# A change to a kernel

A Trainium2 kernel in raw Bass. Each change is traced through the code before it is run; then its result is given, and at the end why.

## The inputs

From the reference program:

~~~python
kernel_name = 'mk_gnn_resnorm_d2_gnn_r8_6564ee'
_drawn_inputs = setup_inputs
def setup_inputs(seed: int=0):
    np.random.seed(seed)
    _w = jnp.asarray
    def _rec_inputs():
        import jax
        import jax.numpy as jnp
        _gk = jax.random.key(seed)
        x = -0.000202 + 1 * jax.random.normal(jax.random.fold_in(_gk, 1), (12500, 256), jnp.float32)
        src = jax.random.randint(jax.random.fold_in(_gk, 2), (200000,), 0, 12500, jnp.int32)
        dst = jax.random.randint(jax.random.fold_in(_gk, 3), (200000,), 0, 12500, jnp.int32)
        _o = jnp.argsort(dst, stable=True)
        src = src[_o]
        dst = dst[_o]
        return (x, src, dst)
    x, src, dst = _rec_inputs()
    def _L0_gnn_setup():
        import jax, jax.numpy as jnp
        import numpy as np
        N_NODES = 3125
        N_EDGES = 50000
        D = 256
        key = jax.random.key(seed)
        k1, k2, k3, k4, k5 = jax.random.split(key, 5)
        feat = jax.random.normal(k1, (N_NODES, D), dtype=jnp.float32)
        src = jax.random.randint(k2, (N_EDGES,), 0, N_NODES, dtype=jnp.int32)
        dst = jax.random.randint(k3, (N_EDGES,), 0, N_NODES, dtype=jnp.int32)
        a = float(np.sqrt(6.0 / (D + D)))
        W1 = jax.random.uniform(k4, (D, D), minval=-a, maxval=a, dtype=jnp.float32)
        W2 = jax.random.uniform(k5, (D, D), minval=-a, maxval=a, dtype=jnp.float32)
        b = jnp.zeros((D,), dtype=jnp.float32)
        return {'feat': feat, 'W1': W1, 'W2': W2, 'b': b, 'src': src, 'dst': dst}
    _L0_gnn_all = _L0_gnn_setup()
    _L0_gnn_in = {k: v for k, v in _L0_gnn_all.items() if k in ('W1', 'W2', 'b')}
    del _L0_gnn_all
    def _L1_gnn_setup():
        import jax, jax.numpy as jnp
        import numpy as np
        N_NODES = 12500
        N_EDGES = 200000
        IN_DIM = 256
        OUT_DIM = 256
        key = jax.random.key(seed)
        k1, k2, k3 = jax.random.split(key, 3)
        x = jax.random.normal(k1, (N_NODES, IN_DIM), dtype=jnp.float32)
        limit = 0.1 * np.sqrt(6.0 / (IN_DIM + OUT_DIM))
        W = jax.random.uniform(k2, (OUT_DIM, IN_DIM), dtype=jnp.float32, minval=-limit, maxval=limit)
        b = jnp.zeros((OUT_DIM,), dtype=jnp.float32)
        edge_index = jax.random.randint(k3, (2, N_EDGES), 0, N_NODES, dtype=jnp.int64)
        return {'x': x, 'W': W, 'b': b, 'edge_index': edge_index}
    _L1_gnn_all = _L1_gnn_setup()
    _L1_gnn_in = {k: v for k, v in _L1_gnn_all.items() if k in ('W', 'b')}
    del _L1_gnn_all
    return {'x': x, 'src': src, 'dst': dst, 'L0_gnn_W1': _L0_gnn_in['W1'], 'L0_gnn_W2': _L0_gnn_in['W2'], 'L0_gnn_b': _L0_gnn_in['b'], 'L1_gnn_W': _L1_gnn_in['W'], 'L1_gnn_b': _L1_gnn_in['b']}
def setup_inputs(seed=0):
    import zlib
    import numpy as np
    out = dict(_drawn_inputs(seed))
    spreads = {'L0_gnn_b': (0.0, 0.8), 'L1_gnn_b': (0.0, 0.1)}
    factors = {'L0_gnn_W2': 3.893}
    for name, (base, spread) in spreads.items():
        noise = np.random.default_rng([zlib.crc32(name.encode()), seed]).standard_normal(out[name].shape)
        drawn = base * np.exp(spread * noise) if base else spread * noise
        out[name] = jnp.asarray(drawn.astype(out[name].dtype))
    for name, factor in factors.items():
        out[name] = (out[name] * factor).astype(out[name].dtype)
    return out
~~~

## The kernel

This version passes the check below. Parts that the changes do not touch are left out, as marked.

~~~python
import concourse.bass as bass
from concourse import mybir
from contextlib import ExitStack
F32, BF16, I32 = mybir.dt.float32, mybir.dt.bfloat16, mybir.dt.int32
ALU = mybir.AluOpType
ACT = mybir.ActivationFunctionType
AX = mybir.AxisListType
P = 128
D = 256
KF = D // P
NODES = 12500
EDGES = 200000
NW = -(-NODES // P)
NPAD = NW * P
LAST_ROWS = NODES - (NW - 1) * P
ROUNDS = NW // 2
U = 32
TILES = ROUNDS * U
GT = 8
GR = U // GT
GROUPS = TILES // GT
DW = D + 1
PITCH = 264
ACC_W = NW + 1
BLOCKS = -(-TILES // P)
FULL_TILES = EDGES // P
LAST_EDGES = EDGES - FULL_TILES * P
LAST_BLOCK_TILES = TILES - (BLOCKS - 1) * P
PAD_SRC = NPAD - 1
PAD_DST = NODES
HB = 16
SB = 4
STEP_BATCHES = 112
STEP_TILES = STEP_BATCHES * SB
SRC_BATCHES = (TILES - STEP_TILES) // HB
HI = NW
GPB = P // GT
LAST_K = 1
FIND_K = 0
FIND_U = 8
TURN_U = 20
MIX_U = 24
AHEAD = 3
HOTS = 4
SUMS = 2
QT = U // 4
FINAL = -(-EDGES // P) - (ROUNDS - 1) * U
X_CHUNKS = [(w, w + 7) for w in range(0, NW, 7)]
KEPT = 6
KEPT_ROUNDS = ROUNDS - 2
KEPT_TILES = KEPT * KEPT_ROUNDS
UNIT = 3
KEPT_UNITS = KEPT_TILES // UNIT
UNITS = U * PITCH // (UNIT * D)
X_EVERY = 4
BASES_AT = 78
NAT_AT = NW * D - 4 * BLOCKS * P
KE = KEPT * P
DUMP = NPAD
LOOP_FIRST, LOOP_END = 2, ROUNDS - 1
def gnn(nc, x, src, dst, w1, w2, b0, wl, b1, out):
    table = [nc.dram_tensor("scaled_x", (NPAD, D), F32, kind="Internal").ap(),
             nc.dram_tensor("x1", (NPAD, D), F32, kind="Internal").ap()]
    kept = nc.dram_tensor("kept_rows", (KEPT_ROUNDS, P, KEPT * D), F32, kind="Internal").ap()
    base_dram = nc.dram_tensor("group_bases", (BLOCKS * GPB,), I32, kind="Internal").ap()
    sums_dram = [nc.dram_tensor(f"sums{n}", (NPAD + P, DW), F32, kind="Internal").ap() for n in range(2)]
    with ExitStack() as ctx:
        def sb(name, shape, dt=F32):
            return ctx.enter_context(nc.sbuf_tensor(name, shape, dt))
        def sem(name):
            return ctx.enter_context(nc.semaphore(name))
        big = sb("big", [P, ACC_W * DW])
        acc = big[:, :].rearrange("p (w f) -> p w f", w=ACC_W)
        x_all = big[:, 0:NW * D].rearrange("p (w f) -> p w f", w=NW)
        ring = sb("ring", [P, U, PITCH])
        ring_flat = ring[:, :, :].rearrange("p u f -> p (u f)")
        early = [ring_flat[:, n * UNIT * D:(n + 1) * UNIT * D] for n in range(UNITS)]
        staging = big[:, NAT_AT:NW * D]
        nat = [staging[:, n * BLOCKS * P:(n + 1) * BLOCKS * P] for n in range(2)]
# ... lines 80 to 111 left out
        floor_i = sb("floor_i", [BLOCKS, GPB], I32)
        floor_late = sb("floor_late", [BLOCKS, GPB // GR, GR - LAST_K - 1], I32)
        floor_f = sb("floor_f", [BLOCKS, GPB])
        gmin_i = sb("gmin_i", [BLOCKS, GPB], I32)
# ... lines 116 to 121 left out
        r = sb("r", [P, NW])
        r_kept = sb("r_kept", [P, KEPT * (KEPT_ROUNDS + 1)])
        root = sb("root", [P, NW])
        columns = sb("columns", [P, P])
# ... lines 126 to 129 left out
        b1_s = sb("b1_s", [P, D])
        x_t = [sb(f"x_t{n}", [P, D]) for n in range(2)]
        a_t = [sb(f"a_t{n}", [P, 2, KF, P]) for n in range(2)]
        out_t = [sb(f"out_t{n}", [P, D]) for n in range(2)]
        sums_space = sb("sums_space", [P, KEPT * NW])
        sums_t = sums_space[:, 0:2 * DW].rearrange("p (s f) -> p s f", s=2)
        block_hot = sums_space[:, :].rearrange("p (b t n) -> p b t n", b=2, t=UNIT)
        wl_s = [a_t[n][:, 0, :, :] for n in range(2)]
        e = [sb(f"e{n}", [P, D]) for n in range(2)]
        step_rows = [e[n][:, 0:HI] for n in range(2)]
        scal = sb("scal", [P, 8])
        pair = [scal[:, 2 * n:2 * n + 2] for n in range(4)]
        stats = sb("stats", [P, 2, 6])
        mv = sb("mv", [P, 2, 2])
        banks = ctx.enter_context(nc.psum_tensor("banks", [P, 8, 512], F32))
        def group_sum(buf):
            return banks[:, buf, 0:DW]
        hist = banks[:, 4, 0:HI]
        step_sums = banks[:, 3, 0:HI]
        turned = [banks[:, 4 + s, :] for s in range(2)]
        project = [banks[:, 6, s * D:(s + 1) * D] for s in range(2)]
        found = banks[:, 2:4, 0:UNIT * NW].rearrange("p b (t n) -> p b t n", t=UNIT)
        lane_row = banks[:, 7, 0:P]
        consts_made = sem("consts_made")
        edges_loaded = [sem(f"edges_loaded{n}") for n in range(2)]
        edges_padded = sem("edges_padded")
        weights_loaded = sem("weights_loaded")
        x_loaded = sem("x_loaded")
        x_padded = sem("x_padded")
        edges_float = sem("edges_float")
        edges_turned = sem("edges_turned")
        edges_in_cols = sem("edges_in_cols")
        bounds_made = sem("bounds_made")
        bounds_turned = sem("bounds_turned")
        bounds_read = sem("bounds_read")
        bad_counted = sem("bad_counted")
        bad_summed = sem("bad_summed")
        bases_made = sem("bases_made")
        bases_stored = sem("bases_stored")
        bases_loaded = sem("bases_loaded")
        bases_float = sem("bases_float")
        bases_spread = sem("bases_spread")
        flag_made = sem("flag_made")
# ... lines 173 to 191 left out
        places_found = sem("places_found")
        r_kept_made = sem("r_kept_made")
        ring_ones = sem("ring_ones")
        x_scaled_act = sem("x_scaled_act")
# ... lines 196 to 233 left out
        def group_no(layer, i, k):
            return layer * GROUPS + i * GR + k
        def node_no(layer, m):
            return layer * ROUNDS + m
        @block.sync
        def _(sp):
            for s in range(2):
                sp.sem_inc(stored[s], 16)
            sp.dma_start(first_src[:, :], src[U * P:U * P + KE].rearrange("(t p) -> p t", p=P),
                         allow_slow_non_contiguous=True).then_inc(first_in, 16)
            sp.wait_ge(edges_padded, 1)
            for n, edges in enumerate((src, dst)):
# ... lines 246 to 251 left out
                sp.dma_start(v[FULL_TILES - whole:FULL_TILES - whole + 1, BLOCKS - 1, 0:LAST_EDGES],
                             edges[FULL_TILES * P:EDGES].rearrange("(p e) -> p e", p=1)).then_inc(edges_loaded[n], 16)
            def load_x_chunk(first, end):
                if end * D > NAT_AT:
                    sp.wait_ge(x_padded, 1)
                whole = min(end, NW - 1)
                sp.dma_start(x_all[:, first:whole, :],
                             x[first * P:whole * P, :].rearrange("(w p) f -> p w f", p=P)).then_inc(x_loaded, 16)
                if end == NW:
                    sp.dma_start(x_all[0:LAST_ROWS, NW - 1, :], x[(NW - 1) * P:NODES, :]).then_inc(x_loaded, 16)
            def load_weights():
                sp.dma_start(w1_s[:, :, :], w1.rearrange("(k p) n -> p k n", p=P)).then_inc(weights_loaded, 16)
                sp.dma_start(w2_s[:, :, :], w2.rearrange("(k p) n -> p k n", p=P)).then_inc(weights_loaded, 16)
                sp.dma_start(wl_s[0].rearrange("p a b -> p (a b)"), wl[0:P, :]).then_inc(weights_loaded, 16)
                sp.dma_start(wl_s[1].rearrange("p a b -> p (a b)"), wl[P:D, :]).then_inc(weights_loaded, 16)
                sp.dma_start(b0_s[:, :], b0.rearrange("(a n) -> a n", a=1).to_broadcast([P, D])).then_inc(weights_loaded, 16)
                sp.dma_start(b1_s[:, :], b1.rearrange("(a n) -> a n", a=1).to_broadcast([P, D])).then_inc(weights_loaded, 16)
            def pass_bases():
                sp.wait_ge(bases_made, 1)
                sp.dma_start(base_dram.rearrange("(b j) -> b j", b=BLOCKS), gmin_i[:, :]).then_inc(bases_stored, 16)
                sp.wait_ge(bases_stored, 16)
                sp.dma_start(base_row[:, :], base_dram.rearrange("(a n) -> a n", a=1)).then_inc(bases_loaded, 16)
            def store_kept(n):
                place, half = n % UNITS, n % (KEPT // UNIT)
                sp.wait_ge(early_in[place], 16 * UNIT * (n // UNITS + 1))
                sp.dma_start(kept[n * UNIT // KEPT, :, half * UNIT * D:(half + 1) * UNIT * D],
                             early[place]).then_inc(kept_out[place], 16)
# ... lines 279 to 286 left out
            def load_x(layer, m, w, s):
                if layer == 1:
                    rows = table[1][bass.ds(w * P, P), :]
                    sp.dma_start(x_t[s][:, :], rows).then_inc(x_in[s], 16)
                elif isinstance(w, int) and w == NW - 1:
                    sp.dma_start(x_t[s][0:LAST_ROWS, :], x[w * P:NODES, :]).then_inc(x_in[s], 16)
                else:
                    sp.dma_start(x_t[s][:, :], x[bass.ds(w * P, P), :]).then_inc(x_in[s], 16)
            def store(layer, m, w, s):
                sp.wait_ge(out_ready[s], node_no(layer, m) + 1)
                if layer == 0:
                    sp.dma_start(table[1][bass.ds(w * P, P), :], out_t[s][:, :]).then_inc(stored[s], 16)
                elif isinstance(w, int) and w == NW - 1:
                    sp.dma_start(out[w * P:NODES, :], out_t[s][0:LAST_ROWS, :]).then_inc(stored[s], 16)
                else:
                    sp.dma_start(out[bass.ds(w * P, P), :], out_t[s][:, :]).then_inc(stored[s], 16)
            def next_pair(layer, m):
                sp.wait_ge(var_ready, node_no(layer, m) + 1)
                for s in range(2):
                    load_x(layer, m + 1, 2 * m + 2 + s, s)
                for s in range(2):
                    store(layer, m, 2 * m + s, s)
            def layer_end(layer):
                for s in range(2):
                    sp.wait_ge(stored[s], 16 * ((layer + 1) * ROUNDS + 1))
                if layer == 0:
                    sp.sem_inc(table1_whole, 1)
            def sum_rows(layer, s, w):
                sp.dma_start(sums_t[:, s, :], sums_dram[layer][bass.ds(w * P, P), :]).then_inc(sums_in, 16)
            def load_kept(i):
                sp.wait_ge(groups_done, group_no(0, i - 1, 0) + 1)
                sp.dma_start(ring[:, 0:KEPT, 0:D], kept[bass.ds(i - 1, 1), :, :].rearrange(
                    "a p (t f) -> p (a t) f", t=KEPT)).then_inc(kept_in, 16)
            def load_places(i):
                if not (isinstance(i, int) and i == 1):
                    sp.wait_ge(places_made, i - 1)
                sp.dma_start(place_src[:, :], src[bass.ds(i * U * P, KE)].rearrange("(a n) -> a n", a=1)
                             .to_broadcast([P, KE])).then_inc(places_in, 16)
            def middle_round(layer, i, kept_ahead=False, places_ahead=False):
                if kept_ahead:
                    load_kept(i + 1)
                if places_ahead:
                    load_places(i + 2)
                next_pair(layer, i - 1)
# ... lines 331 to 377 left out
        def _(g):
            nc.gpsimd.iota(lane[:, :], pattern=[[0, 1]], base=0, channel_multiplier=1,
                           allow_small_or_imprecise_dtypes=True).then_inc(consts_made, 1)
            nc.gpsimd.iota(floor_i[:, :], pattern=[[2 * P, GPB // GR], [0, GR]], base=-2 * P,
                           channel_multiplier=2 * P * (GPB // GR)).then_inc(consts_made, 1)
            nc.gpsimd.iota(floor_late[:, :, :], pattern=[[2 * P, GPB // GR], [0, GR - LAST_K - 1]], base=0,
                           channel_multiplier=2 * P * (GPB // GR)).then_inc(consts_made, 1)
            nc.gpsimd.iota(dump_row[:, :], pattern=[[0, 1]], base=DUMP, channel_multiplier=1,
                           allow_small_or_imprecise_dtypes=True).then_inc(consts_made, 1)
            nc.gpsimd.memset(ident[:, :], 0.0).then_inc(consts_made, 1)
            nc.gpsimd.memset(lower[:, :], 1.0).then_inc(consts_made, 1)
# ... lines 389 to 391 left out
            nc.gpsimd.iota(columns[:, :], pattern=[[1, P]], base=0, channel_multiplier=0,
                           allow_small_or_imprecise_dtypes=True).then_inc(consts_made, 1)
            nc.gpsimd.memset(between[:, :], 0.0).then_inc(consts_made, 1)
            g.wait_ge(consts_made, 11)
# ... lines 396 to 399 left out
            for n, (value, offset) in enumerate(((0.25, 0), (-0.25, 1), (0.25, 1 - P))):
                g.wait_ge(consts_made, 13 + n)
                nc.gpsimd.affine_select(out=between[:, :], in_=between[:, :], compare_op=ALU.not_equal, fill=value,
                                        base=offset, pattern=[[-1, P]], channel_multiplier=1).then_inc(consts_made, 1)
            def gather_quarter(layer, i, q, end=U, first=0):
                g.wait_ge(idx_ready, (layer * ROUNDS + i) * 4 + q + 1)
                g.sem_inc(gather_turn, 1)
                for u in range(max(q * QT, first), min((q + 1) * QT, end)):
                    g.indirect_dma_start(ring[:, u, 0:D], None, table[layer],
                                         bass.IndirectOffsetOnAxis(ap=idx[:, u:u + 1], axis=0)).then_inc(rows_in[u], 16)
            def gather_kept(n):
                place, t = n // UNIT % UNITS, n % UNIT
                if t == 0 and n >= UNITS * UNIT:
                    g.wait_ge(kept_out[place], 16 * (n // (UNITS * UNIT)))
                tile = (n // KEPT + 1) * U + n % KEPT
                sources = first_src[:, n:n + 1] if n < KEPT else src_col[:, tile:tile + 1]
                g.indirect_dma_start(early[place][:, t * D:(t + 1) * D], None, x,
                                     bass.IndirectOffsetOnAxis(ap=sources, axis=0)).then_inc(early_in[place], 16)
            g.wait_ge(first_in, 16)
            for n in range(KEPT):
# ... lines 420 to 442 left out
            with g.Else():
                g.wait_ge(sums_zeroed, 64)
                g.sem_inc(tile_over, 1)
                for layer in range(2):
                    if layer == 1:
                        g.wait_ge(table1_whole, 1)
                    with g.Fori(0, TILES) as t:
                        g.wait_ge(one_idx_ready, layer * TILES + t + 1)
                        g.sem_inc(gather_turn, 1)
                        g.indirect_dma_start(ring[:, 0, 0:D], None, table[layer],
                                             bass.IndirectOffsetOnAxis(ap=idx[:, 0:1], axis=0)).then_inc(row_in, 16)
                        g.wait_ge(comb_ready, layer * TILES + t + 1)
                        g.sem_inc(gather_turn, 1)
# ... lines 456 to 461 left out
        def _(act):
# ... lines 463 to 470 left out
            def step_batch(n, third):
                act.wait_ge(steps_used, n + 1)
                act.sem_inc(act_turn, 1)
                for t in range(SB):
                    for digit, (first, size) in enumerate(((0, P), (P, HI))):
                        last = nc.scalar.activation(steps[:, third, t, first:first + size], columns[:, 0:size], ACT.Sign,
                                                    bias=step_digits[:, digit, bass.ds(n * SB + t, 1)], scale=-1.0)
                last.then_inc(steps_made, 1)
# ... lines 479 to 492 left out
            for c, (first, end) in enumerate(X_CHUNKS):
                act.wait_ge(x_scaled, c + 1)
                act.sem_inc(act_turn, 1)
                nc.scalar.dma_start(table[0][first * P:end * P, :].rearrange("(w p) f -> p w f", p=P),
                                    x_all[:, first:end, :]).then_inc(table_stored[c], 16)
            act.wait_ge(w_turned, 1)
            nc.scalar.copy(wt_s[:, :, :], banks[:, 0, :].rearrange("p (k o) -> p k o", k=KF)).then_inc(w_copied, 1)
            for c, (first, end) in enumerate(X_CHUNKS):
                if c % 2 == 1:
                    act.wait_ge(table_stored[c], 16)
                    whole = big[:, first * D:end * D].rearrange("p (w f) -> p w f", f=D)
                    last = nc.scalar.copy(whole, zeros[:, 0:D].unsqueeze(1).to_broadcast([P, end - first, D]))
            last.then_inc(acc_zeroed_act, 1)
            def refill(layer, i, q):
                act.wait_ge(groups_done, group_no(layer, i, q) + 1)
                act.sem_inc(act_turn, 1)
                nc.scalar.copy(idx[:, q * QT:(q + 1) * QT],
                               src_col[:, bass.ds(i * U + U + q * QT, QT)]).then_inc(idx_ready, 1)
            def clear_sums(m):
                act.wait_ge(mixed, 2 * m + 2)
                act.sem_inc(act_turn, 1)
                nc.scalar.copy(acc[:, bass.ds(2 * m, 2), :],
                               zeros[:, :].unsqueeze(1).to_broadcast([P, 2, DW])).then_inc(acc_zeroed, 1)
            def take_sums(m, sums):
                act.sem_inc(act_turn, 1)
                nc.scalar.copy(halves[:, :, 0, :], sums[:, :, 0:D]).then_inc(sums_taken, 1)
            def take_turned(layer, m):
                parts = 2 if layer == 0 else 1
                for s in range(2):
                    act.wait_ge(halves_turned, 2 * node_no(layer, m) + s + 1)
                    if s == 0:
                        act.wait_ge(projected, 2 * node_no(layer, m) + 2)
                    act.sem_inc(act_turn, 1)
                    nc.scalar.copy(a_t[s][:, 0:parts, :, :].rearrange("p h k n -> p (h k n)"),
                                   turned[s][:, 0:parts * D]).then_inc(a_ready[s], 1)
            def roots(layer, m):
                if layer == 0:
                    act.wait_ge(square_ready, m + 1)
                    nc.scalar.activation(pair[2], pair[1], ACT.Sqrt).then_inc(norm_ready, 1)
                act.wait_ge(var_ready, node_no(layer, m) + 1)
                nc.scalar.activation(pair[3], mv[:, :, 1], ACT.Sqrt, bias=epsilon[:, 0:1]).then_inc(var_rooted, 1)
            def scale_kept(i):
                act.wait_ge(kept_in, 16 * i)
                act.sem_inc(act_turn, 1)
                act.wait_ge(r_kept_made, i)
                act.sem_inc(act_turn, 1)
                for u in range(KEPT):
                    last = nc.scalar.activation(ring[:, u, 0:D], ring[:, u, 0:D], ACT.Copy,
                                                scale=r_kept[:, bass.ds(i * KEPT + u, 1)])
                last.then_inc(kept_scaled, 1)
            def round_(layer, i, finish, with_kept=False):
                if with_kept:
                    scale_kept(i)
                for q in range(4):
                    if finish and q == LAST_K + 1:
                        if layer == 0:
                            clear_sums(i - 1)
                        else:
                            act.wait_ge(groups_added, group_no(layer, i, LAST_K + 1) + SUMS)
                            take_sums(i - 1, acc[:, bass.ds(2 * i - 2, 2), :])
                        take_turned(layer, i - 1)
                    refill(layer, i, q)
                    if finish and q == LAST_K + 1:
                        roots(layer, i - 1)
            act.wait_ge(flag_made, 1)
            disordered = act.value_load(flag[0:1, 0:1], min_val=0, max_val=1)
            with act.If(disordered == 0):
                for c in range(len(X_CHUNKS)):
                    act.wait_ge(table_stored[c], 16)
                for layer in range(2):
                    if layer == 1:
                        act.wait_ge(table1_whole, 1)
                    round_(layer, 0, False)
                    with act.Fori(1, ROUNDS - 1) as i:
                        round_(layer, i, True, with_kept=layer == 0)
                    round_(layer, ROUNDS - 1, True)
                    if layer == 0:
                        clear_sums(ROUNDS - 1)
                    else:
                        act.wait_ge(groups_added, 2 * GROUPS + SUMS)
                        take_sums(ROUNDS - 1, acc[:, NW - 2:NW, :])
                    take_turned(layer, ROUNDS - 1)
                    roots(layer, ROUNDS - 1)
            with act.Else():
                for layer in range(2):
                    with act.Fori(0, TILES) as t:
                        act.wait_ge(tile_over, layer * TILES + t + 1)
                        act.sem_inc(act_turn, 1)
                        nc.scalar.copy(idx[:, 0:1], src_col[:, bass.ds(t, 1)]).then_inc(one_idx_ready, 1)
                    with act.Fori(0, ROUNDS) as m:
                        if layer == 1:
                            act.wait_ge(sums_in, 32 * (node_no(layer, m) + 1))
                            take_sums(m, sums_t)
                        take_turned(layer, m)
                        roots(layer, m)
        @block.vector
        def _(v):
            def ordered():
                v.drain()
            def hot_batch(n, batch, half):
                v.wait_ge(hot_used, n + 1)
                for digit, hots, size in ((src_lo, lo_hot, P), (src_hi, hi_hot, HI)):
                    vals = digit[:, bass.ds(batch * HB, HB)]
                    last = nc.vector.tensor_tensor(hots[half], lane_row[:, 0:size].unsqueeze(1).to_broadcast([P, HB, size]),
                                                   vals.unsqueeze(2).to_broadcast([P, HB, size]), ALU.is_equal)
                last.then_inc(hot_made, 1)
            v.sem_inc(groups_added, SUMS)
            last_block = (BLOCKS - 1) * P
            nc.vector.memset(nat_i[0][:, last_block:last_block + P], PAD_SRC)
# ... lines 602 to 671 left out
            v.wait_ge(bad_summed, 1)
            nc.vector.tensor_scalar(flag[:, :], banks[0:1, 2, 0:1], 0.0, None, ALU.is_gt).then_inc(flag_made, 1)
            v.wait_ge(bases_loaded, 16)
            nc.vector.tensor_scalar(block_row[:, :], base_row[:, :], P - 1, None, ALU.bitwise_and)
# ... lines 676 to 691 left out
            def group_hot(first_tile, buf):
                rel = dst_rel[:, bass.ds(first_tile, GT)].unsqueeze(2).to_broadcast([P, GT, P])
                nc.vector.tensor_tensor(dst_hot[:, buf, :, :],
                                        lane_row.unsqueeze(1).to_broadcast([P, GT, P]),
                                        rel, ALU.is_equal).then_inc(dst_hot_made, 1)
            def make_places(i):
                v.wait_ge(places_in, 16 * i)
                nc.vector.tensor_scalar(place_src[:, :], place_src[:, :], P - 1, None, ALU.bitwise_and)
                ordered()
                nc.vector.tensor_scalar(place_hot[:, :], place_src[:, :], lane[:, 0:1], None,
                                        ALU.is_equal).then_inc(places_made, 1)
                shape = [P, 2, UNIT, NW]
                blocks = src_hi[:, bass.ds(i * U, KEPT)].rearrange("p (b t) -> p b t", b=2)
                nc.vector.tensor_tensor(block_hot, lane_row[:, 0:NW].unsqueeze(1).unsqueeze(1).to_broadcast(shape),
                                        blocks.unsqueeze(3).to_broadcast(shape), ALU.is_equal)
                ordered()
            def find_r(i):
                v.wait_ge(places_found, i)
                nc.vector.tensor_tensor(found, found, block_hot, ALU.mult)
                ordered()
                nc.vector.tensor_reduce(r_kept[:, bass.ds(i * KEPT, KEPT)].rearrange("p (b t) -> p b t", b=2), found, AX.X,
                                        ALU.add).then_inc(r_kept_made, 1)
            nc.vector.memset(big[:, NW * D:ACC_W * DW], 0.0)
            for c, (first, end) in enumerate(X_CHUNKS):
# ... lines 716 to 723 left out
            def load_block(i, k):
                return v.value_load(block_row[0:1, bass.ds(i * GR + k, 1)], min_val=0, max_val=NW - 1)
            def add_group(layer, i, k, block):
                v.wait_ge(groups_done, group_no(layer, i, k) + 1)
                for n in range(2):
                    here = big[:, bass.ds((block + n) * DW, DW)]
                    last = nc.vector.scalar_tensor_tensor(here, group_sum(k % SUMS), here_mask[:, n, bass.ds(i * GR + k, 1)],
                                                          here, ALU.mult, ALU.add)
                last.then_inc(groups_added, 1)
            def mix(m, sums):
                two = bass.ds(2 * m, 2)
                nc.vector.scalar_tensor_tensor(pair[0], sums[:, :, D], 0.0, r[:, two], ALU.is_gt, ALU.mult)
                for s in range(2):
                    v.wait_ge(x_in[s], 16 * (m + 1))
                    nc.vector.scalar_tensor_tensor(halves[:, s, 0, :], x_t[s][:, :], root[:, bass.ds(2 * m + s, 1)],
                                                   sums[:, s, 0:D], ALU.mult, ALU.add)
                    nc.vector.tensor_tensor(halves[:, s, 1, :], x_t[s][:, :], sums[:, s, 0:D],
                                            ALU.mult).then_inc(mixed, 1)
                ordered()
            def finish_sums(layer, m, sums):
                for s in range(2):
                    v.wait_ge(stored[s], 16 * (node_no(layer, m) + 1))
                if layer == 0:
                    v.wait_ge(projected, 2 * m + 4)
                    for s in range(2):
                        nc.vector.scalar_tensor_tensor(e[s][:, :], project[s], scal[:, s:s + 1], b0_s[:, :],
                                                       ALU.mult, ALU.add)
                    ordered()
                    for s in range(2):
                        nc.vector.scalar_tensor_tensor(e[s][:, :], e[s][:, :], 0.01, e[s][:, :], ALU.mult, ALU.max)
                    ordered()
                    for s in range(2):
                        nc.vector.tensor_tensor_reduce(out=out_t[s][:, :], in0=e[s][:, :], in1=e[s][:, :], scale=1.0,
                                                       scalar=0.0, op0=ALU.mult, op1=ALU.add,
                                                       accum_out=scal[:, 2 + s:3 + s])
                    ordered()
                    v.sem_inc(square_ready, 1)
                else:
                    nc.vector.tensor_scalar(pair[0], sums[:, :, D], 1.0, None, ALU.add)
                    ordered()
                    nc.vector.reciprocal(pair[1], pair[0])
                    ordered()
                    nc.vector.tensor_tensor(pair[2], pair[1], sums[:, :, D], ALU.mult)
                    ordered()
                    for s in range(2):
                        v.wait_ge(x_in[s], 16 * (node_no(1, m) + 1))
                        nc.vector.scalar_tensor_tensor(e[s][:, :], b1_s[:, :], scal[:, 4 + s:5 + s], x_t[s][:, :],
                                                       ALU.mult, ALU.add)
                    ordered()
                    v.wait_ge(projected, NW + 2 * m + 4)
                    for s in range(2):
                        nc.vector.scalar_tensor_tensor(out_t[s][:, :], project[s], scal[:, 2 + s:3 + s], e[s][:, :],
                                                       ALU.mult, ALU.add)
                    ordered()
            def moments(layer, m):
                if layer == 0:
                    v.wait_ge(norm_ready, m + 1)
                    nc.vector.tensor_scalar(pair[2], pair[2], 1e-12, None, ALU.max)
                    ordered()
                    nc.vector.reciprocal(pair[0], pair[2])
                    ordered()
                    for s in range(2):
                        nc.vector.scalar_tensor_tensor(out_t[s][:, :], e[s][:, :], scal[:, s:s + 1], x_t[s][:, :],
                                                       ALU.mult, ALU.add)
                    ordered()
                for s in range(2):
                    nc.vector.bn_stats(stats[:, s, :], out_t[s][:, :])
                ordered()
                for s in range(2):
                    nc.vector.bn_aggr(mv[:, s, :], stats[:, s, :])
                ordered()
                v.sem_inc(var_ready, 1)
            def norm(layer, m):
                v.wait_ge(var_rooted, node_no(layer, m) + 1)
                nc.vector.reciprocal(pair[3], pair[3])
                ordered()
                for s in range(2):
                    nc.vector.tensor_scalar(out_t[s][:, :], out_t[s][:, :], mv[:, s, 0:1], scal[:, 6 + s:7 + s],
                                            ALU.subtract, ALU.mult).then_inc(out_ready[s], 1)
                ordered()
            def round_(layer, i, finish, find=False):
                block = load_block(i, 0)
                for k in range(GR):
                    first_tile = i * U + (k + AHEAD) * GT
                    group_hot(first_tile, (k + AHEAD) % HOTS)
                    if find and k == FIND_K:
                        make_places(i + 1)
                    if find and k == FIND_K + 1:
                        find_r(i + 1)
                    add_group(layer, i, k, block)
                    if k < GR - 1:
                        block = load_block(i, k + 1)
                    ordered()
                    if finish and k >= LAST_K:
                        done = acc[:, bass.ds(2 * i - 2, 2), :]
                        if k == LAST_K and layer == 0:
                            mix(i - 1, done)
                        if k == LAST_K + 1:
                            finish_sums(layer, i - 1, done)
                            moments(layer, i - 1)
                        if k == LAST_K + 2:
                            norm(layer, i - 1)
            v.wait_ge(w_copied, 1)
            v.wait_ge(weights_loaded, 96)
            v.wait_ge(flag_made, 1)
            disordered = v.value_load(flag[0:1, 0:1], min_val=0, max_val=1)
            with v.If(disordered == 0):
                v.wait_ge(acc_zeroed_act, 1)
                ordered()
                for layer in range(2):
                    if layer == 1:
                        v.wait_ge(acc_zeroed, ROUNDS)
                    round_(layer, 0, False, find=layer == 0)
                    with v.Fori(1, KEPT_ROUNDS) as i:
                        round_(layer, i, True, find=layer == 0)
                    for i in range(KEPT_ROUNDS, ROUNDS):
                        round_(layer, i, True)
                    if layer == 0:
                        mix(ROUNDS - 1, acc[:, NW - 2:NW, :])
                    finish_sums(layer, ROUNDS - 1, acc[:, NW - 2:NW, :])
                    moments(layer, ROUNDS - 1)
                    norm(layer, ROUNDS - 1)
            with v.Else():
                v.wait_ge(acc_zeroed_act, 1)
                ordered()
                v.sem_inc(acc_zeroed, 1)
                for layer in range(2):
                    with v.Fori(0, TILES) as t:
                        n = layer * TILES + t
                        v.wait_ge(tile_over, n + 1)
                        nc.vector.tensor_copy(scal[:, 5:6], dst_col[:, bass.ds(t, 1)]).then_inc(dcol_ready, 1)
                        ordered()
                        v.wait_ge(drow_spread, n + 1)
                        nc.vector.tensor_scalar(same(ring), banks[:, 0, 0:P], scal[:, 5:6], None,
                                                ALU.is_equal).then_inc(same_ready, 1)
                        ordered()
                        nc.vector.tensor_tensor_reduce(out=ring[:, 3, 0:P], in0=same(ring), in1=lower[:, :], scale=1.0,
                                                       scalar=0.0, op0=ALU.mult, op1=ALU.add, accum_out=scal[:, 6:7])
# ... lines 862 to 869 left out
                        v.wait_ge(combined, n + 1)
                        nc.vector.tensor_copy(ring[:, 1, 0:DW], banks[:, 1, 0:DW])
                        ordered()
                        v.sem_inc(comb_ready, 1)
                    with v.Fori(0, ROUNDS) as m:
                        v.wait_ge(sums_in, 32 * (node_no(layer, m) + 1))
                        if layer == 0:
                            mix(m, sums_t)
                        finish_sums(layer, m, sums_t)
                        moments(layer, m)
                        norm(layer, m)
        @block.tensor
        def _(pe):
# ... lines 883 to 886 left out
            def turn_edges(n):
                pe.wait_ge(edges_float, n + 1)
                for b in range(BLOCKS):
                    rows = P if b < BLOCKS - 1 else LAST_BLOCK_TILES
                    last = nc.tensor.transpose(banks[:, 4 * n + b // 4, (b % 4) * P:(b % 4) * P + rows],
                                               nat[n][0:rows, b * P:(b + 1) * P], ident[0:rows, 0:rows])
                last.then_inc(edges_turned, 1)
            def hist_batch(n, half, first, last_one):
                pe.wait_ge(hot_made, n + 1)
                for t in range(HB):
                    last = nc.tensor.matmul(hist, lo_hot[half][:, t, :], hi_hot[half][:, t, :],
                                            start=first and t == 0, stop=last_one and t == HB - 1)
                last.then_inc(hot_used, 1)
            def step_batch(n, third, first, last_one):
                pe.wait_ge(steps_made, n + 1)
                for t in range(SB):
                    last = nc.tensor.matmul(step_sums, steps[:, third, t, 0:P], steps[:, third, t, P:P + HI],
                                            start=first and t == 0, stop=last_one and t == SB - 1)
                last.then_inc(steps_used, 1)
# ... lines 906 to 913 left out
            def span(n, first):
                for half in range(2):
                    hist_batch(2 * n + half, half, first and half == 0, False)
                    for third in ((0, 1), (2,))[half]:
                        step_batch(3 * n + third, third, first and third == 0, False)
# ... lines 919 to 921 left out
            for k in range(SRC_BATCHES // 2 * 3, STEP_BATCHES):
                step_batch(k, k % 3, False, k == STEP_BATCHES - 1)
            pe.wait_ge(step_diffs_made, 1)
            nc.tensor.matmul(hist, between[:, :], step_rows[1], start=False, stop=True).then_inc(counts_whole, 1)
            pe.wait_ge(bounds_read, 1)
            pe.wait_ge(weights_loaded, 96)
            for o, half in enumerate(wl_s):
                for k in range(KF):
                    last = nc.tensor.transpose(banks[:, 0, k * D + o * P:k * D + (o + 1) * P], half[:, k, :], ident[:, :])
            last.then_inc(w_turned, 1)
            pe.wait_ge(bad_counted, 1)
            nc.tensor.matmul(banks[0:1, 2, 0:1], bad[:, 0:1], ones[0:BLOCKS, 0:1],
                             start=True, stop=True).then_inc(bad_summed, 1)
            pe.wait_ge(bases_float, 1)
            nc.tensor.matmul(banks[:, 7, P:P + GROUPS], ones[0:1, :], base_row_f[:, 0:GROUPS],
                             start=True, stop=True).then_inc(bases_spread, 1)
            def turn_halves(layer, m):
                for s in range(2):
                    if layer == 0:
                        pe.wait_ge(mixed, 2 * m + s + 1)
                    elif s == 0:
                        pe.wait_ge(sums_taken, m + 1)
                    for h in range(2 if layer == 0 else 1):
                        for k in range(KF):
                            place = (h * KF + k) * P
                            last = nc.tensor.transpose(turned[s][:, place:place + P], halves[:, s, h, k * P:(k + 1) * P],
                                                       ident[:, :])
                    last.then_inc(halves_turned, 1)
            def products(layer, m):
                weights = (w1_s, w2_s) if layer == 0 else (wt_s,)
                for s in range(2):
                    pe.wait_ge(a_ready[s], node_no(layer, m) + 1)
                    parts = [(a_t[s][:, h, k, :], w[:, k, :]) for h, w in enumerate(weights) for k in range(KF)]
                    for n, (left, right) in enumerate(parts):
                        last = nc.tensor.matmul(project[s], left, right, start=n == 0, stop=n == len(parts) - 1)
                    last.then_inc(projected, 1)
            def find_places(i):
                pe.wait_ge(places_made, i)
                for t in range(KEPT):
                    last = nc.tensor.matmul(found[:, t // UNIT, t % UNIT, :], place_hot[:, t * P:(t + 1) * P], r[:, :],
                                            start=True, stop=True)
                last.then_inc(places_found, 1)
            def round_(layer, i, finish, end=U, with_kept=False, find=False):
                for k in range(GR):
                    pe.wait_ge(dst_hot_made, group_no(layer, i, k) + 1)
                    pe.wait_ge(groups_added, group_no(layer, i, k) + 1)
                    tiles = range(k * GT, min((k + 1) * GT, end))
                    for u in tiles:
                        if with_kept and u < KEPT:
                            pe.wait_ge(kept_scaled, i)
                        elif u < KEPT:
                            rounds_before = (layer * 2 + i) if layer else (0 if isinstance(i, int) and i == 0 else 1)
                            pe.wait_ge(rows_in[u], 16 * (rounds_before + 1))
                        else:
                            rounds_before = layer * (ROUNDS if u < FINAL else ROUNDS - 1) + i
                            pe.wait_ge(rows_in[u], 16 * (rounds_before + 1))
                        last = nc.tensor.matmul(group_sum(k % SUMS), dst_hot[:, k % HOTS, u - k * GT, :], ring[:, u, 0:DW],
                                                start=u == tiles[0], stop=u == tiles[-1])
                        if u == tiles[-1]:
                            last.then_inc(groups_done, 1)
                        if find and u == FIND_U - 1:
                            find_places(i + 1)
                        if finish and u == TURN_U - 1:
                            turn_halves(layer, i - 1)
                        if finish and u == MIX_U - 1:
                            products(layer, i - 1)
            pe.wait_ge(r_made, 1)
            pe.wait_ge(w_copied, 1)
            pe.wait_ge(ring_ones, 1)
            pe.wait_ge(flag_made, 1)
            disordered = pe.value_load(flag[0:1, 0:1], min_val=0, max_val=1)
            with pe.If(disordered == 0):
                for layer in range(2):
                    first = layer == 0
                    round_(layer, 0, False, find=first)
                    round_(layer, 1, True, with_kept=first, find=first)
                    with pe.Fori(LOOP_FIRST, KEPT_ROUNDS) as i:
                        round_(layer, i, True, with_kept=first, find=first)
                    round_(layer, KEPT_ROUNDS, True, with_kept=first)
                    round_(layer, ROUNDS - 1, True, FINAL)
                    turn_halves(layer, ROUNDS - 1)
                    products(layer, ROUNDS - 1)
            with pe.Else():
                for layer in range(2):
                    with pe.Fori(0, TILES) as t:
                        n = layer * TILES + t
                        pe.wait_ge(dcol_ready, n + 1)
                        nc.tensor.matmul(banks[:, 0, 0:P], scal[:, 5:6].to_broadcast([P, P]), ident[:, :],
                                         start=True, stop=True).then_inc(drow_spread, 1)
                        pe.wait_ge(same_ready, n + 1)
                        pe.wait_ge(row_in, 16 * (n + 1))
                        nc.tensor.matmul(banks[:, 1, 0:DW], same(ring), ring[:, 0, 0:DW],
                                         start=True, stop=True).then_inc(combined, 1)
                    with pe.Fori(0, ROUNDS) as m:
                        turn_halves(layer, m)
                        products(layer, m)
def same(ring):
    return ring[:, 2, 0:P]
_INS = ["x", "src", "dst", "L0_gnn_W1", "L0_gnn_W2", "L0_gnn_b", "L1_gnn_W", "L1_gnn_b"]
def kernel(**inputs):
    import numpy as np
    import concourse.bacc as bacc
    from concourse import mybir as mb
    from concourse.bass_utils import run_bass_kernel_spmd
    nc = bacc.Bacc("TRN2", target_bir_lowering=False, num_devices=1)
    arrays, args = {}, []
    for name in _INS:
        a = np.ascontiguousarray(inputs[name])
        arrays[f"in_{name}"] = a
        args.append(nc.dram_tensor(f"in_{name}", a.shape, mb.dt.from_np(a.dtype), kind="ExternalInput").ap())
    result = nc.dram_tensor("result", (NODES, D), mb.dt.float32, kind="ExternalOutput").ap()
# ... lines 1033 to 1036 left out
~~~

## The check

Each version is built for the chip and then run in the instruction-level simulator with its race detector on. The run must end, and the outputs must be finite and agree with the reference within bounds. A version can fail by a data race, a semaphore race, a deadlock, NaN or inf, wrong values, a read of memory that it has not written, or a refusal by the build. The simulator fills memory that was never written with NaN and refuses most reads of bytes that still belong to an earlier tile.

## Change 1, to the kernel above

~~~diff
--- before.py
+++ after.py
@@ -38,11 +38,12 @@
 LAST_K = 1
 FIND_K = 0
 FIND_U = 8
-TURN_U = 20
-MIX_U = 24
+TURN_U = 24
+LAST_TURN_U = 20
+LAST_MIX_U = 24
 AHEAD = 3
 HOTS = 4
-SUMS = 2
+SUMS = 4
 QT = U // 4
 FINAL = -(-EDGES // P) - (ROUNDS - 1) * U
 X_CHUNKS = [(w, w + 7) for w in range(0, NW, 7)]
@@ -148,7 +149,7 @@
         step_sums = banks[:, 3, 0:HI]
         turned = [banks[:, 4 + s, :] for s in range(2)]
         project = [banks[:, 6, s * D:(s + 1) * D] for s in range(2)]
-        found = banks[:, 2:4, 0:UNIT * NW].rearrange("p b (t n) -> p b t n", t=UNIT)
+        found = banks[:, 5:8:2, P:P + UNIT * NW].rearrange("p b (t n) -> p b t n", t=UNIT)
         lane_row = banks[:, 7, 0:P]
         consts_made = sem("consts_made")
         edges_loaded = [sem(f"edges_loaded{n}") for n in range(2)]
@@ -540,19 +541,22 @@
                     last = nc.scalar.activation(ring[:, u, 0:D], ring[:, u, 0:D], ACT.Copy,
                                                 scale=r_kept[:, bass.ds(i * KEPT + u, 1)])
                 last.then_inc(kept_scaled, 1)
-            def round_(layer, i, finish, with_kept=False):
+            def round_(layer, i, sums, ended, with_kept=False, last=False):
                 if with_kept:
                     scale_kept(i)
                 for q in range(4):
-                    if finish and q == LAST_K + 1:
+                    if sums and q == LAST_K + 1:
                         if layer == 0:
                             clear_sums(i - 1)
                         else:
                             act.wait_ge(groups_added, group_no(layer, i, LAST_K + 1) + SUMS)
                             take_sums(i - 1, acc[:, bass.ds(2 * i - 2, 2), :])
+                    if sums and q == (LAST_K + 1 if last else GR - 1):
                         take_turned(layer, i - 1)
                     refill(layer, i, q)
-                    if finish and q == LAST_K + 1:
+                    if ended and q == 0:
+                        roots(layer, i - 2)
+                    if last and q == LAST_K + 1:
                         roots(layer, i - 1)
             act.wait_ge(flag_made, 1)
             disordered = act.value_load(flag[0:1, 0:1], min_val=0, max_val=1)
@@ -562,10 +566,11 @@
                 for layer in range(2):
                     if layer == 1:
                         act.wait_ge(table1_whole, 1)
-                    round_(layer, 0, False)
-                    with act.Fori(1, ROUNDS - 1) as i:
-                        round_(layer, i, True, with_kept=layer == 0)
-                    round_(layer, ROUNDS - 1, True)
+                    round_(layer, 0, False, False)
+                    round_(layer, 1, True, False, layer == 0)
+                    with act.Fori(2, ROUNDS - 1) as i:
+                        round_(layer, i, True, True, layer == 0)
+                    round_(layer, ROUNDS - 1, True, True, last=True)
                     if layer == 0:
                         clear_sums(ROUNDS - 1)
                     else:
@@ -801,7 +806,7 @@
                     nc.vector.tensor_scalar(out_t[s][:, :], out_t[s][:, :], mv[:, s, 0:1], scal[:, 6 + s:7 + s],
                                             ALU.subtract, ALU.mult).then_inc(out_ready[s], 1)
                 ordered()
-            def round_(layer, i, finish, find=False):
+            def round_(layer, i, sums, ended, find=False, last=False):
                 block = load_block(i, 0)
                 for k in range(GR):
                     first_tile = i * U + (k + AHEAD) * GT
@@ -814,15 +819,18 @@
                     if k < GR - 1:
                         block = load_block(i, k + 1)
                     ordered()
-                    if finish and k >= LAST_K:
-                        done = acc[:, bass.ds(2 * i - 2, 2), :]
-                        if k == LAST_K and layer == 0:
-                            mix(i - 1, done)
-                        if k == LAST_K + 1:
-                            finish_sums(layer, i - 1, done)
-                            moments(layer, i - 1)
-                        if k == LAST_K + 2:
-                            norm(layer, i - 1)
+                    if ended and k == 0:
+                        finish_sums(layer, i - 2, acc[:, bass.ds(2 * i - 4, 2), :])
+                        moments(layer, i - 2)
+                    if ended and k == LAST_K:
+                        norm(layer, i - 2)
+                    if sums and k == LAST_K and layer == 0:
+                        mix(i - 1, acc[:, bass.ds(2 * i - 2, 2), :])
+                    if last and k == LAST_K + 1:
+                        finish_sums(layer, i - 1, acc[:, bass.ds(2 * i - 2, 2), :])
+                        moments(layer, i - 1)
+                    if last and k == LAST_K + 2:
+                        norm(layer, i - 1)
             v.wait_ge(w_copied, 1)
             v.wait_ge(weights_loaded, 96)
             v.wait_ge(flag_made, 1)
@@ -833,11 +841,12 @@
                 for layer in range(2):
                     if layer == 1:
                         v.wait_ge(acc_zeroed, ROUNDS)
-                    round_(layer, 0, False, find=layer == 0)
-                    with v.Fori(1, KEPT_ROUNDS) as i:
-                        round_(layer, i, True, find=layer == 0)
-                    for i in range(KEPT_ROUNDS, ROUNDS):
-                        round_(layer, i, True)
+                    round_(layer, 0, False, False, layer == 0)
+                    round_(layer, 1, True, False, layer == 0)
+                    with v.Fori(2, KEPT_ROUNDS) as i:
+                        round_(layer, i, True, True, layer == 0)
+                    round_(layer, KEPT_ROUNDS, True, True)
+                    round_(layer, ROUNDS - 1, True, True, last=True)
                     if layer == 0:
                         mix(ROUNDS - 1, acc[:, NW - 2:NW, :])
                     finish_sums(layer, ROUNDS - 1, acc[:, NW - 2:NW, :])
@@ -961,7 +970,7 @@
                     last = nc.tensor.matmul(found[:, t // UNIT, t % UNIT, :], place_hot[:, t * P:(t + 1) * P], r[:, :],
                                             start=True, stop=True)
                 last.then_inc(places_found, 1)
-            def round_(layer, i, finish, end=U, with_kept=False, find=False):
+            def round_(layer, i, finish, end=U, with_kept=False, find=False, last_one=False):
                 for k in range(GR):
                     pe.wait_ge(dst_hot_made, group_no(layer, i, k) + 1)
                     pe.wait_ge(groups_added, group_no(layer, i, k) + 1)
@@ -981,9 +990,11 @@
                             last.then_inc(groups_done, 1)
                         if find and u == FIND_U - 1:
                             find_places(i + 1)
-                        if finish and u == TURN_U - 1:
+                        if finish and u == (LAST_TURN_U if last_one else TURN_U) - 1:
+                            if find:
+                                pe.wait_ge(r_kept_made, i + 1)
                             turn_halves(layer, i - 1)
-                        if finish and u == MIX_U - 1:
+                        if finish and u == (LAST_MIX_U if last_one else U) - 1:
                             products(layer, i - 1)
             pe.wait_ge(r_made, 1)
             pe.wait_ge(w_copied, 1)
@@ -998,7 +1009,7 @@
                     with pe.Fori(LOOP_FIRST, KEPT_ROUNDS) as i:
                         round_(layer, i, True, with_kept=first, find=first)
                     round_(layer, KEPT_ROUNDS, True, with_kept=first)
-                    round_(layer, ROUNDS - 1, True, FINAL)
+                    round_(layer, ROUNDS - 1, True, FINAL, last_one=True)
                     turn_halves(layer, ROUNDS - 1)
                     products(layer, ROUNDS - 1)
             with pe.Else():
~~~

### Trace

1. Hunks in order.
- Constants: `TURN_U` 20→24, new `LAST_TURN_U=20`, `LAST_MIX_U=24`, `SUMS` 2→4; `group_sum` now uses banks 0–3.
- `found` moves from banks 2,3 to banks 5 and 7, columns 128..421.
- ACT `round_`: `take_turned(i-1)` at q=3, `roots(i-2)` at q=0; last round keeps the old places. Round 1 peeled.
- DVE `round_`: `finish_sums`/`moments(i-2)` at k=0, `norm(i-2)` and `mix(i-1)` at k=1. Rounds peeled.
- PE `round_`: `turn_halves` at u=23 behind a new `r_kept_made` wait, `products` at u=31; last round at 19 and 23.

2. Numbers. NW=98, ROUNDS=49, GR=4, GROUPS=196, KEPT_ROUNDS=47, FINAL=1563−1536=27. `found` ends at column 128+294=422 ≤ 512; each matmul writes 98 fp32 columns within one bank.

3. `SUMS=4`. `v.sem_inc(groups_added, SUMS)` starts at 4. PE group g waits for g+1, met once group g−4 is added, the last user of that bank. ACT waits `group_no(layer,i,2)+4`: groups up to (i,1) added, the same meaning as before. The flag read of bank 2 is ordered by `flag_made`, `wt_s` by `w_copied`. The last reader of `step_sums` (bank 3) is left out. `start=u == tiles[0]` opens each group.

4. `found` in bank 5 against `turned[1]`. PE writes `found(i+1)` at u=7 of round i, after `places_made ≥ i+1` (DVE round i, k=0). DVE there follows `add_group(i-1,3)`, not `products(i-2)`, which comes after the `groups_done` matmul. But PE itself ran `products(i-2)` at u=31 of round i−1, which waits `a_ready[1]`, the ACT copy out of bank 5. Closed. In reverse, `pe.wait_ge(r_kept_made, i + 1)` puts `find_r(i+1)` before `turn_halves`. In round 47 (no find), `find_r(47)` ran in DVE round 46 and PE waited for it in round 46.

5. `found` in bank 7 beside `lane_row` (columns 0..127). DVE `make_places(i+1)` increments `places_made` on the `place_hot` op, then issues the `block_hot` op, which reads `lane_row[:, 0:NW]` in bank 7. PE `find_places` waits only `places_made` and writes `found[:,1]` in bank 7 for t=3..5. Is the PE write ordered against that DVE read? PE reaches u=7 only after `groups_done` for group (i,0) is attached at the same u; `find_places` follows at once. DVE then runs `add_group(i,0)`, `finish_sums`, and at k=1 `group_hot`, which reads `lane_row` again, before `find_r` waits `places_found`. So two DVE reads of bank 7 (`block_hot`, and `group_hot` at k=1) have no semaphore order against the PE writes to bank 7. The bytes are disjoint (0..127 against 128..421), all partitions shared. The Trainium skill, "PSUM — Partial Sum Buffer", states that a TensorE write and a VectorE read on one bank and quadrant collide even at different addresses. This is met in layer 0, round 0, in `find_places(1)`. In the old version `found` sat in banks 2–3, which no engine read in that window. Also, `find_r` multiplies `found` in place with one PSUM input and `block_hot` in SBUF: legal.

6. Columns 128..323 of bank 7 hold the spread bases (`P:P+GROUPS`). `found[:,1]` overwrites them. The reader is left out; `find_places(1)` follows `places_made`, issued by DVE after its prologue, so a DVE reader in that prologue comes first in the queue. `start=True` clears bits, not data, so `lane_row` survives.

7. `x_t` and the sync queue. `next_pair(layer,m)` waits `var_ready ≥ m+1`, then loads `x_t` for pair m+1. In DVE round i: `moments(i-2)` at k=0 raises `var_ready` to i−1, SP loads pair i−1, `mix(i-1)` at k=1 waits `x_in ≥ 16·i`. Consistent, if SP reaches `next_pair(i-2)`. SP `middle_round(j)` runs `load_kept(j+1)`, `load_places(j+2)`, `next_pair(j-1)`. `next_pair(j-1)` now ends with stores waiting `out_ready` from `norm(j-1)` in DVE round j+1, k=1. So `middle_round(j+1)` starts after that.

8. Is there a cycle through SP? `middle_round(j)` starts after `norm(j-2)`, DVE round j, k=1. It loads `kept(j+1)` and places j+2. DVE round j+1 at k=0 needs `places_in ≥ 16(j+2)`: loaded after `places_made ≥ j+1`, from round j. Available. ACT round j+1 needs `kept_in ≥ 16(j+1)`: `load_kept(j+1)` waits `groups_done ≥ 4j+1`. Available. `norm(j-2)` needs `roots(j-2)` in ACT round j, q=0, after `scale_kept(j)` and `refill(j,0)`; `kept(j)` came in `middle_round(j-1)`. No cycle. The SP peeling (lines 331–377) is left out.

9. ACT/PE order. ACT round i: q=2 `clear_sums(i-1)` waits `mixed`; `refill(2)` waits group (i,2) done at u=23; q=3 `take_turned(i-1)` waits `halves_turned` (u=23) and `projected ≥ 2(i-1)+2`, from `products(i-2)`. PE u=24..31 need gathered rows from round i−1 refills. `products(i-1)` waits `a_ready`, made before `refill(3)`. `groups_done` for k=3 precedes it. No cycle.

10. `project` reuse. `products(i-1)` at u=31 of round i overwrites bank 6, read by `finish_sums(i-2)` at DVE round i, k=0. Layer 0: `mixed` → `turn_halves` orders it. Layer 1: `take_sums` waits groups (i,1) added, after `finish_sums(i-2)` and its drain. In the last round `products(47)` at u=23 has the same chain.

11. `pair[0]`. `mix(i-1)` writes it at round i, k=1; `finish_sums(i-1)` reads it at round i+1, k=0; `moments` overwrites it afterwards. `norm` uses `pair[3]`. Round 48: finish(46), mix(47), finish(47), then tail mix(48). Intact. Layer 0 `finish_sums` does not read `sums`, so the early `clear_sums` is harmless. Layer 1 reads `acc[..., D]` late, and layer 1 never clears.

12. `halves`. `mix(i-1)` overwrites what `turn_halves(i-2)` read; `finish_sums(i-2)` waited `projected` first. Layer 1: `take_sums(i-1)` follows `take_turned(i-2)`, which waited `halves_turned`. Closed. `stored[s]` wait in `finish_sums(i-2)` needs store i−3, made after round i−1.

13. Weighing. Semaphore counts, slots and the moved finishing stages close on printed lines. The remaining fault is step 5: `find_places` writes bank 7 while `block_hot` and `group_hot` read `lane_row` in the same bank with no wait between them, from round 0 and in all 47 find rounds. The bytes are disjoint, so the outcome depends on the detector checking by bank; whether it does, the Trainium skill does not say. If it checks by address only, the version should pass. The forecast is a PSUM bank conflict reported as a data race.

Verdict before the run: it fails with a data race (chance of passing: 42 in 100).

### Result

The version failed with a data race.

~~~text
PsumBankConflict: PSUM bank conflict (core 0): PE WRITE(banks) and the earlier DVE READ(banks) both use PSUM bank 7, partitions 0-31, and nothing orders them: the earlier instruction is DVE instruction #266 and engine PE is only synchronized with DVE instructions through #265.
Prior Instruction I-3613 : DVE TensorTensor out=[dt.float32@sums_space_set:[[588, 128], [1, 588]]] in=[dt.float32@banks_set+3584:[[4096, 128], [0, 2], [0, 3], [1, 98]], dt.bfloat16@src_hi_set+32:[[1568, 128], [1, 6], [0, 98]]] op=AluOpType.is_equal 
Current Instruction I-5807 :  PE Matmult out=[dt.float32@banks_set+3712:[[4096, 128], [1, 98]]] in=[dt.float32@r_set:[[98, 128], [1, 98]], dt.float32@dst_col_set+384:[[1568, 128], [1, 128]]] start_tensor_calc=True stop_tensor_calc=True tile_size=(128, 128) tile_position=(0, 0) 
~~~

## Trying a fix

Step 5 found this. Offset 3584 is bank 7, column 0: `block_hot` reading `lane_row` as DVE #266. Offset 3712 is column 128, `found` at t=3. `places_made` covers only #265. Moving `found` to banks 4 and 5 avoids later `lane_row` reads too.

~~~diff
--- before.py
+++ after.py
@@ -150,5 +150,5 @@
         turned = [banks[:, 4 + s, :] for s in range(2)]
         project = [banks[:, 6, s * D:(s + 1) * D] for s in range(2)]
-        found = banks[:, 5:8:2, P:P + UNIT * NW].rearrange("p b (t n) -> p b t n", t=UNIT)
+        found = banks[:, 4:6, 0:UNIT * NW].rearrange("p b (t n) -> p b t n", t=UNIT)
         lane_row = banks[:, 7, 0:P]
         consts_made = sem("consts_made")
~~~

Banks 4 and 5 hold only `turned` in these rounds. `products(i-2)` waited both `a_ready` semaphores, so ACT's copies precede `find_places`; `r_kept_made` puts `find_r` before `turn_halves`. Each bank takes 294 of 512 columns. Bank 4 was also `hist`, whose left-out readers likely precede `places_made` or `w_copied`. The remaining risk is a fault hidden behind this one, in banks 2 and 3 now used for group sums or in the left-out sync peeling. Chance of passing: 84 in 100.

The patched version passed the check.

The pass confirms that the reported pair is gone and that no second fault stood behind it in the checked run, banks 2 and 3 included; the patched version was not run on a chip. The patch cures the fault by moving `found` to other banks, adds no wait and gives up no part of the change. The forecast guessed at left-out readers of `hist`, which it marked as likely. The left-out readers of what `turn_edges(1)` writes to banks 4 and 5 stand in the same case: only the run speaks for them. Moving the `places_made` increment to the `block_hot` op would order the reported read, but not `group_hot` at k=1, which DVE issues later.

## Why change 1 failed

The rule comes from the message and from the Trainium skill's "PSUM — Partial Sum Buffer": two engines on one bank and quadrant need ordering even at different columns. That page reports a collision error and wrong reads on trn2, so an overlap in time on a chip would raise that error (not run). Before the change the increment sat on the same op, but `found` lay in banks 2–3, apart from `lane_row`.

The trace in hindsight. Step 5 decided it and named the reported pair. Its second pair, `group_hot` at k=1, also leaves with the repair; no run reports it. The message settles step 13's doubt: the detector checks by bank.

Steps 3, 6 and 8 rested in part on left-out lines, so step 13's "close on printed lines" claims too much.

Step 7 holds but leaves a condition unstated: the load of pair i−1 also needs the reads of `x_t` for pair i−2 done, by `mix` and `moments` in layer 0 and by `finish_sums` in layer 1, and `var_ready` covers them. Step 5's "DVE then runs `add_group(i,0)`, `finish_sums`" holds from round 2 on; in rounds 0 and 1 `ended` is False and no `finish_sums` runs, which leaves the missing order as it is. Step 12's "made after round i−1" is inexact: store i−3 waits for `norm(i-3)`, at k=1 of DVE round i−1, and not for the end of that round.

To carry over. When a matmul output moves into a PSUM bank that holds another tensor, list every VectorE or ScalarE read or write of that bank in the quadrants the matmul writes, disjoint columns included. For each, find the wait that puts it before the matmul or after it. Check which instruction carries the increment: a read issued after it is not covered.
